# A change to a kernel

A Trainium2 kernel in raw Bass. Each change is traced through the code before it is run; then its result is given, and at the end why.

## The inputs

From the reference program:

~~~python
kernel_name = 'mk_gnn_resnorm_d1_gnn_r64_a62aba'
_drawn_inputs = setup_inputs
def setup_inputs(seed: int=0):
    np.random.seed(seed)
    _w = jnp.asarray
    def _rec_inputs():
        import jax
        import jax.numpy as jnp
        _gk = jax.random.key(seed)
        x = -0.0003713 + 1 * jax.random.normal(jax.random.fold_in(_gk, 1), (100000, 128), jnp.float32)
        src = jax.random.randint(jax.random.fold_in(_gk, 2), (50000,), 0, 100000, jnp.int32)
        dst = jnp.minimum((100000 * jax.random.uniform(jax.random.fold_in(_gk, 3), (50000,)) ** 2.0).astype(jnp.int32), 99999)
        _o = jnp.argsort(dst, stable=True)
        src = src[_o]
        dst = dst[_o]
        edge_attr_64 = 0.000155561 + 1.00019 * jax.random.normal(jax.random.fold_in(_gk, 11), (50000, 64), jnp.float32)
        return (x, src, dst, edge_attr_64)
    x, src, dst, edge_attr_64 = _rec_inputs()
    def _L0_gnn_setup():
        import jax, jax.numpy as jnp
        import numpy as np
        N, E, D, ED = (100000, 9375, 128, 64)
        RMS_EPS = 1.1920929e-07
        DEG_POWER = 0.5
        key = jax.random.key(seed)
        ks = jax.random.split(key, 12)
        s = 0.05
        return {'x': jax.random.normal(ks[0], (N, D), jnp.float32), 'edge_index': jax.random.randint(ks[1], (2, E), 0, N, jnp.int32), 'edge_attr': jax.random.normal(ks[2], (E, ED), jnp.float32), 'W1n': jax.random.normal(ks[3], (D, D), jnp.float32) * s, 'b1n': jnp.zeros((D,), jnp.float32), 'W2n': jax.random.normal(ks[4], (D, D), jnp.float32) * s, 'b2n': jnp.zeros((D,), jnp.float32), 'W1e': jax.random.normal(ks[5], (ED, D), jnp.float32) * s, 'b1e': jnp.zeros((D,), jnp.float32), 'W2e': jax.random.normal(ks[6], (D, D), jnp.float32) * s, 'b2e': jnp.zeros((D,), jnp.float32), 'gin_eps': jnp.float32(0.0), 'rms_w': jnp.ones((D,), jnp.float32)}
    _L0_gnn_all = _L0_gnn_setup()
    _L0_gnn_in = {k: v for k, v in _L0_gnn_all.items() if k in ('W1n', 'b1n', 'W2n', 'b2n', 'W1e', 'b1e', 'W2e', 'b2e', 'gin_eps', 'rms_w')}
    del _L0_gnn_all
    return {'x': x, 'src': src, 'dst': dst, 'edge_attr_64': edge_attr_64, 'L0_gnn_W1n': _L0_gnn_in['W1n'], 'L0_gnn_b1n': _L0_gnn_in['b1n'], 'L0_gnn_W2n': _L0_gnn_in['W2n'], 'L0_gnn_b2n': _L0_gnn_in['b2n'], 'L0_gnn_W1e': _L0_gnn_in['W1e'], 'L0_gnn_b1e': _L0_gnn_in['b1e'], 'L0_gnn_W2e': _L0_gnn_in['W2e'], 'L0_gnn_b2e': _L0_gnn_in['b2e'], 'L0_gnn_gin_eps': _L0_gnn_in['gin_eps'], 'L0_gnn_rms_w': _L0_gnn_in['rms_w']}
def setup_inputs(seed=0):
    import zlib
    import numpy as np
    out = dict(_drawn_inputs(seed))
    spreads = {'L0_gnn_b1n': (0.0, 0.413),
     'L0_gnn_b2n': (0.0, 0.1),
     'L0_gnn_b1e': (0.0, 2.0),
     'L0_gnn_b2e': (0.0, 2.0),
     'L0_gnn_rms_w': (1.0, 0.2)}
    factors = {'edge_attr_64': 6.833, 'L0_gnn_W1e': 6.826, 'L0_gnn_W2e': 5.415}
    for name, (base, spread) in spreads.items():
        noise = np.random.default_rng([zlib.crc32(name.encode()), seed]).standard_normal(out[name].shape)
        drawn = base * np.exp(spread * noise) if base else spread * noise
        out[name] = jnp.asarray(drawn.astype(out[name].dtype))
    for name, factor in factors.items():
        out[name] = (out[name] * factor).astype(out[name].dtype)
    return out
~~~

## The kernel

This version passes the check below. Parts that the changes do not touch are left out, as marked.

~~~python
import concourse.bass as bass
from concourse import mybir
from contextlib import ExitStack
class Count:
    def __init__(self, i, per, base):
        self.i, self.per, self.base = i, per, base
    def __add__(self, k):
        return Count(self.i, self.per, self.base + k)
    def __sub__(self, k):
        return Count(self.i, self.per, self.base - k)
    def __mul__(self, k):
        return Count(self.i, self.per * k, self.base * k)
    def __floordiv__(self, k):
        assert self.per % k == 0
        return Count(self.i, self.per // k, self.base // k)
    def value(self):
        return self.i * self.per + self.base if self.base >= 0 else self.i * self.per - -self.base
def build(nc, x, src, dst, edge_attr, W1n, b1n, W2n, b2n, W1e, b1e, W2e, b2e, gin_eps, rms_w, out):
    f32 = mybir.dt.float32
    bf16 = mybir.dt.bfloat16
    f16 = mybir.dt.float16
    i32 = mybir.dt.int32
    ALU = mybir.AluOpType
    ACT = mybir.ActivationFunctionType
    P = 128
    N, D = x.shape
    E, ED = edge_attr.shape
    RMS_EPS = 1.1920929e-07
    LN_EPS = 1e-05
    TB = 4
    W = TB * P
    TILES = -(-E // P)
    BATCHES = -(-TILES // TB)
    BATCHES += BATCHES % 2
    FULL = E // P
    REST = E - FULL * P
    CH = TB
    assert BATCHES * TB <= CH * P and FULL // P == CH - 1
    NO_NODE = 2 * N
    SKIP = 1000000.0
    HIGH = -(-N // P)
    HIGH += HIGH % 2
    HCH = -(-HIGH // P)
    NPP = N // P
    NREM = N - NPP * P
    BN = 16
    SPB = BN // TB
    BLOCKS = -(-(NPP + 1) // BN)
    LASTC = NPP - (BLOCKS - 1) * BN
    assert 0 < LASTC < BN
    STEPS = SPB * BLOCKS
    XR, AR = 4, 2
    agg_d = nc.dram_tensor("agg_scratch", (N, D), f32)
    tab_d = nc.dram_tensor("rsqrt_degree_scratch", (HCH * P * P, 1), f32)
    seg_d = nc.dram_tensor("segment_number_scratch", (CH * P * P,), bf16)
    agg_rows = agg_d[:, :]
    tab_rows = tab_d[:, :]
    with ExitStack() as ctx:
        def sb(name, shape, dt=f32):
            return ctx.enter_context(nc.sbuf_tensor(name, shape, dt))
        def sem(name):
            return ctx.enter_context(nc.semaphore(name))
        def sems(name, n):
            return [sem(f"{name}{i}") for i in range(n)]
        ident = sb("ident", [P, P])
        iota_i = sb("iota_i", [P, HIGH], i32)
        iota_h = sb("iota_h", [P, HIGH], f16)
        gidx_i = sb("gidx_i", [P, CH, P], i32)
        gidx = sb("gidx", [P, CH, P])
        ones = sb("ones", [P, P])
        ones_b = sb("ones_b", [P, P], bf16)
        on = sb("on", [P, 2, BN, D])
        w1e = sb("w1e", [ED, D])
# ... lines 74 to 86 left out
        def sb(name, shape, dt=f32):
            return early.enter_context(nc.sbuf_tensor(name, shape, dt))
        src_r = sb("src_r", [P, CH, P], i32)
        dst_r = sb("dst_r", [P, CH, P], i32)
        nxt_r = sb("nxt_r", [P, CH, P], i32)
        prv_r = sb("prv_r", [P, CH, P], i32)
        hi_r = sb("hi_r", [P, CH, P], i32)
        lo_r = sb("lo_r", [P, CH, P], i32)
        SRC, SCAT, SEG, RDEG, HI, LO = range(6)
        rows = [sb(f"rows{k}", [P, CH, P]) for k in range(6)]
        cols = [sb(f"cols{k}", [P, CH * P]) for k in range(6)]
        dst_f = sb("dst_f", [P, CH, P])
        nxt_f = sb("nxt_f", [P, CH, P])
        prv_f = sb("prv_f", [P, CH, P])
# ... lines 101 to 106 left out
        oh_hi = sb("oh_hi", [P, 2, TB, HIGH], f16)
        oh_lo = sb("oh_lo", [P, 2, TB, P], f16)
        cnt = sb("cnt", [P, HCH * P])
        tab = sb("tab", [P, HCH * P])
        gat_i = sb("gat_i", [P, 2, TB], i32)
        sca_i = sb("sca_i", [P, 2, TB], i32)
        rdg = sb("rdg", [P, 2, TB])
        ea = sb("ea", [P, 2, TB, ED])
        segq = sb("segq", [P, 2, W], bf16)
        xs = sb("xs", [P, 2, TB, D])
        ds = sb("ds", [P, 2, TB])
        eaT = sb("eaT", [ED, 2, W])
        he = sb("he", [P, 2, W])
        msg = sb("msg", [P, 2, TB, D])
# ... lines 121 to 125 left out
        def sb(name, shape, dt=f32):
            return persistent.enter_context(nc.sbuf_tensor(name, shape, dt))
# ... lines 128 to 145 left out
        ps = [ctx.enter_context(nc.psum_tensor(f"bank{i}", [P, 512], f32)) for i in range(8)]
        zero_set = sem("zero_set")
        consts = sem("consts")
# ... lines 149 to 152 left out
        agg_zeroed = sem("agg_zeroed")
# ... lines 154 to 164 left out
        cols_ready = sem("cols_ready")
        seg_out = sem("seg_out")
        onehot = sem("onehot")
        counted = sem("counted")
        cnt_ready = sem("cnt_ready")
        cnt_turned = sem("cnt_turned")
        tab_inv = sem("tab_inv")
        tab_ready = sem("tab_ready")
        tab_out = sem("tab_out")
        ea_in = sems("ea_in", 2)
        segq_in = sems("segq_in", 2)
        xs_in = sems("xs_in", 2)
        ds_in = sems("ds_in", 2)
        scattered = sems("scattered", 2)
        gidx_ready = sem("gidx_ready")
        sidx_ready = sem("sidx_ready")
# ... lines 181 to 186 left out
        masks_ready = sem("masks_ready")
# ... lines 188 to 211 left out
        sp_passed = sem("sp_passed")
        pool_passed = sem("pool_passed")
# ... lines 214 to 218 left out
        def at(n):
            return n.value() if isinstance(n, Count) else n
        def need(eng, s, value):
            if not (isinstance(value, int) and value <= 0):
                eng.wait_ge(s, at(value))
        def apart(eng, passed):
            eng.sem_inc(passed, 1)
        def run(eng, total, unroll, step, tail=0, head=1, peel=0):
            rounds = total // unroll - peel
            for n in range(head * unroll):
                step(n, n % unroll)
            with eng.Fori(head, rounds) as i:
                for u in range(unroll):
                    step(Count(i, unroll, u), u)
            for n in range(rounds * unroll, total + tail):
                step(n, n % unroll)
        def live(n, total):
            return not isinstance(n, int) or 0 <= n < total
# ... lines 237 to 240 left out
        ZERO_COLS = 2 * BN
        ZERO_DMAS = -(-NPP // ZERO_COLS) + 1
        ROW_DMAS = 13
# ... lines 244 to 263 left out
        def _(sp):
# ... lines 265 to 269 left out
            for o, i in ((w1e[:, :], W1e), (w2e[:, :], W2e), (w1n[:, :], W1n), (w2n[:, :], W2n),
# ... lines 271 to 275 left out
                         (bias_f[:, 1, :], b2n.rearrange("(o d) -> o d", o=1).partition_broadcast(P))):
                sp.dma_start(o, i).then_inc(wts_in, 16)
            sp.wait_ge(rows_ready, 1)
            sp.dma_start(seg_d[:].rearrange("(k p c) -> p k c", p=P, c=P), seg_b[:, :, :]).then_inc(seg_out, 16)
            sp.wait_ge(seg_out, 16)
            def edge_loads(b, u):
                s = u % 2
                need(sp, eaT_done, b - 1)
                apart(sp, sp_passed)
                if isinstance(b, int) and b * W + W > E:
                    whole = FULL - b * TB
                    sp.dma_start(ea[:, s, 0:whole, :],
                                 edge_attr[b * W:FULL * P, :].rearrange("(j p) d -> p j d", p=P)).then_inc(ea_in[s], 16)
                    sp.dma_start(ea[0:REST, s, whole, :], edge_attr[FULL * P:E, :]).then_inc(ea_in[s], 16)
                else:
                    sp.dma_start(ea[:, s, :, :],
                                 edge_attr[bass.ds(at(b * W), W), :].rearrange("(j p) d -> p j d", p=P)).then_inc(ea_in[s], 16)
                need(sp, masks_ready, b - 1)
                apart(sp, sp_passed)
                sp.dma_start(segq[:, s, :],
                             seg_d[bass.ds(at(b * W), W)].rearrange("(o c) -> o c", o=1).partition_broadcast(P)
                             ).then_inc(segq_in[s], 16)
            run(sp, BATCHES, 2, edge_loads, peel=1)
            for s in range(2):
                sp.wait_ge(scattered[s], 16 * TB * (BATCHES // 2))
            def node_block(B, u):
                if live(B, BLOCKS):
# ... lines 303 to 325 left out
        def _(pool):
# ... lines 327 to 331 left out
            pool.affine_select(out=ident[:, :], in_=ident[:, :], compare_op=ALU.not_equal, fill=1.0, base=0,
                               pattern=[[-1, P]], channel_multiplier=1).then_inc(ident_s, 1)
            pool.iota(iota_i[:, :], pattern=[[1, HIGH]], base=0, channel_multiplier=0).then_inc(consts, 1)
            pool.iota(gidx_i[:, :, :], pattern=[[P * P, CH], [1, P]], base=0, channel_multiplier=P).then_inc(consts, 1)
            pool.memset(ones[:, :], 1.0).then_inc(consts, 1)
            pool.memset(ones_b[:, :], 1.0).then_inc(consts, 1)
            pool.memset(cnt[:, :], 0.0).then_inc(consts, 1)
            pool.memset(ea[:, :, :, :], 0.0).then_inc(consts, 1)
            def gathers(b, u):
                s = u % 2
                if live(b, BATCHES):
# ... lines 343 to 346 left out
                        pool.indirect_dma_start(out=xs[:, s, j, :], out_offset=None, in_=x,
                                                in_offset=bass.IndirectOffsetOnAxis(ap=gat_i[:, s, j:j + 1], axis=0)
                                                ).then_inc(xs_in[s], 16)
                    if isinstance(b, int) and b == 0:
                        pool.wait_ge(tab_out, 16)
                    need(pool, masks_ready, b - 1)
                    apart(pool, pool_passed)
                    for j in range(TB):
                        pool.indirect_dma_start(out=ds[:, s, j:j + 1], out_offset=None, in_=tab_rows,
                                                in_offset=bass.IndirectOffsetOnAxis(ap=gat_i[:, s, j:j + 1], axis=0)
                                                ).then_inc(ds_in[s], 16)
                c = b - 2
                if live(c, BATCHES):
                    if isinstance(c, int) and c == 0:
# ... lines 361 to 366 left out
                                                out_offset=bass.IndirectOffsetOnAxis(ap=sca_i[:, s, j:j + 1], axis=0),
                                                in_=scaled[:, s, j, :], in_offset=None,
                                                bounds_check=N - 1, oob_is_err=False).then_inc(scattered[s], 16)
            run(pool, BATCHES, 2, gathers, tail=2)
            def node_step(n, u):
                m, s = n - 5, (u - 5) % 4
                if live(m, STEPS):
                    pool.wait_ge(res_ready, at(m + 1))
                    need(pool, y_ready, m - 3)
                    pool.tensor_tensor(rw[:, s, :, :], res[:, s % 2, :, :],
                                       rms_b[:, :].unsqueeze(1).to_broadcast([P, TB, D]), ALU.mult).then_inc(rw_ready, 1)
                m, s = n - 8, (u - 8) % 4
                if live(m, STEPS):
                    pool.wait_ge(mean_ready, at(m + 1))
                    need(pool, fin_ready, m - 3)
                    pool.tensor_tensor(dev[:, s, :, :], yn[:, s % 2, :, :],
                                       neg_mean[:, s % 2, :].unsqueeze(2).to_broadcast([P, TB, D]),
                                       ALU.add).then_inc(dev_ready, 1)
            run(pool, STEPS, SPB * XR, node_step, tail=8)
        @block.scalar
        def _(act):
# ... lines 388 to 393 left out
            act.dma_start(agg_d[NPP * P:N, :], on[0:NREM, 0, 0, :]).then_inc(agg_zeroed, 16)
            act.wait_ge(len_ready, 1)
            act.activation(rows[RDEG][:, :, :], rows[RDEG][:, :, :], ACT.Sqrt).then_inc(rdeg_ready, 1)
            for k in range(6):
                act.wait_ge(cols_turned, k + 1)
                act.activation(cols[k][:, :], ps[4 + k % 2][:, :], ACT.Copy).then_inc(cols_ready, 1)
            act.wait_ge(tab_inv, 1)
            act.activation(tab[:, :], tab[:, :], ACT.Sqrt).then_inc(tab_ready, 1)
            act.wait_ge(tab_ready, 1)
            act.dma_start(tab_d[:, :].rearrange("(c p l) o -> p c (l o)", p=P, l=P),
                          tab[:, :].rearrange("p (c l) -> p c l", l=P)).then_inc(tab_out, 16)
            def tile_out(b, u, j):
                s = u % 2
                t = b * TB + j
                act.wait_ge(tile_summed, at(t + 1))
                act.activation(sums[:, j % 2, :], ps[6 + j % 2][:, 0:D], ACT.Copy).then_inc(sums_ready, 1)
                if j == 0:
                    act.wait_ge(sidx_ready, at(b + 1))
                    need(act, scattered[s], b // 2 * 16 * TB)
                act.activation(scaled[:, s, j, :], ps[6 + j % 2][:, 0:D], ACT.Copy,
                               scale=rdg[:, s, j:j + 1]).then_inc(scaled_ready, 1)
            def edge_step(b, u):
                s = u % 2
                if live(b, BATCHES):
                    act.wait_ge(eaT_done, at(b + 1))
                    need(act, h_done, b - 1)
                    act.activation(eaT[:, s, :], ps[2][0:ED, :], ACT.Copy).then_inc(eaT_ready, 1)
                if live(b - 1, BATCHES):
                    tile_out(b - 1, u - 1, 0)
                if live(b, BATCHES):
                    act.wait_ge(h_done, at(b + 1))
                    need(act, m_done, b - 1)
                    act.activation(he[:, s, :], ps[3][:, :], ACT.Relu, bias=b1e_c[:, 0:1]).then_inc(h_ready, 1)
                if live(b - 1, BATCHES):
                    for j in range(1, TB):
                        tile_out(b - 1, u - 1, j)
            act.wait_ge(wts_in, 160)
            run(act, BATCHES, 2, edge_step, tail=1)
            def node_step(n, u):
                m, s = n - 6, (u - 6) % 2
                if live(m, STEPS):
                    act.wait_ge(rin_ready, at(m + 1))
                    need(act, y_ready, m - 1)
                    act.activation(rrt[:, s, :], rin[:, s, :], ACT.Sqrt).then_inc(rrt_ready, 1)
                m, s = n - 2, (u - 2) % 2
                if live(m, STEPS):
                    act.wait_ge(cT_done, at(m + 1))
                    need(act, hn_done, m - 1)
                    act.activation(cT[:, s, :], ps[s][:, :], ACT.Copy).then_inc(cT_ready, 1)
                m, s = n - 3, (u - 3) % 2
                if live(m, STEPS):
                    act.wait_ge(hn_done, at(m + 1))
                    need(act, o_done, m - 1)
                    act.activation(hn[:, s, :], ps[2 + s][:, :], ACT.Relu, bias=b1n_c[:, 0:1]).then_inc(hn_ready, 1)
                m, s = n - 11, (u - 11) % 2
                if live(m, STEPS):
                    act.wait_ge(vin_ready, at(m + 1))
                    need(act, fin_ready, m - 1)
                    act.activation(vrt[:, s, :], vin[:, s, :], ACT.Sqrt).then_inc(vrt_ready, 1)
                m, s = n - 5, (u - 5) % 2
                if live(m, STEPS):
                    act.wait_ge(res_ready, at(m + 1))
                    need(act, rin_ready, m - 1)
                    for j in range(TB):
                        last = act.activation(squares[:, s, j, :], res[:, s, j, :], ACT.Square,
                                              accum_out=ssq[:, s, j:j + 1])
                    last.then_inc(ssq_ready, 1)
                m, s = n - 9, (u - 9) % 4
                if live(m, STEPS):
                    act.wait_ge(dev_ready, at(m + 1))
                    need(act, vin_ready, m - 1)
                    for j in range(TB):
                        last = act.activation(squares[:, 2 + s % 2, j, :], dev[:, s, j, :], ACT.Square,
                                              accum_out=var_sum[:, s % 2, j:j + 1])
                    last.then_inc(var_ready, 1)
            run(act, STEPS, SPB * XR, node_step, tail=11)
        @block.vector
        def _(dve):
            done = [0]
            def link(ins):
                done[0] += 1
                ins.then_inc(dchain, 1)
                dve.wait_ge(dchain, done[0])
            dve.wait_ge(consts, 6)
            dve.tensor_copy(iota_h[:, :], iota_i[:, :])
            link(dve.tensor_copy(gidx[:, :, :], gidx_i[:, :, :]))
            dve.wait_ge(rows_in, 16 * (ROW_DMAS + 1))
            dve.tensor_copy(dst_f[:, :, :], dst_r[:, :, :])
            dve.tensor_copy(nxt_f[:, :, :], nxt_r[:, :, :])
            dve.tensor_scalar(hi_r[:, :, :], dst_r[:, :, :], 7, None, ALU.arith_shift_right)
            dve.tensor_scalar(lo_r[:, :, :], dst_r[:, :, :], P - 1, None, ALU.bitwise_and)
            dve.tensor_copy(rows[SRC][:, :, :], src_r[:, :, :])
            link(dve.tensor_copy(prv_f[:, :, :], prv_r[:, :, :]))
            dve.tensor_copy(rows[HI][:, :, :], hi_r[:, :, :])
            dve.tensor_copy(rows[LO][:, :, :], lo_r[:, :, :])
            dve.tensor_tensor(nxt_f[:, :, :], dst_f[:, :, :], nxt_f[:, :, :], ALU.is_equal)
            link(dve.tensor_tensor(new_f[:, :, :], dst_f[:, :, :], prv_f[:, :, :], ALU.not_equal))
            dve.scalar_tensor_tensor(rows[SCAT][:, :, :], nxt_f[:, :, :], SKIP, dst_f[:, :, :], ALU.mult, ALU.add)
            link(dve.scalar_tensor_tensor(fst_f[:, :, :], gidx[:, :, :], 1.0, new_f[:, :, :], ALU.add, ALU.mult))
# ... lines 493 to 526 left out
            for j in range(TB):
                last = dve.tensor_copy(bias[:, :, j, :], bias_s[:, :, :])
            link(last)
            dve.wait_ge(cols_ready, 6)
            def count_step(b, u):
                s = u % 2
                need(dve, counted, b - 1)
                for j in range(TB):
                    dve.tensor_scalar(oh_hi[:, s, j, :], iota_h[:, :], cols[HI][:, bass.ds(at(b * TB + j), 1)], None,
                                      ALU.is_equal)
                    dve.tensor_scalar(oh_lo[:, s, j, :], iota_h[:, 0:P], cols[LO][:, bass.ds(at(b * TB + j), 1)], None,
                                      ALU.is_equal).then_inc(onehot, 1)
            run(dve, BATCHES, 2, count_step)
            dve.wait_ge(counted, BATCHES)
            dve.tensor_copy(cnt[:, 0:512], ps[0][:, :])
            dve.tensor_copy(cnt[:, 512:HIGH], ps[1][:, 0:HIGH - 512]).then_inc(cnt_ready, 1)
            dve.wait_ge(cnt_turned, 1)
            dve.tensor_scalar(tab[:, 0:512], ps[4][:, :], 1.0, None, ALU.max)
            link(dve.tensor_scalar(tab[:, 512:HCH * P], ps[5][:, 0:HCH * P - 512], 1.0, None, ALU.max))
            dve.reciprocal(tab[:, :], tab[:, :]).then_inc(tab_inv, 1)
            def gather_indices(b, u):
                dve.tensor_copy(gat_i[:, u % 2, :], cols[SRC][:, bass.ds(at(b * TB), TB)]).then_inc(gidx_ready, 1)
            def edge_step(b, u):
                s = u % 2
                if live(b + 1, BATCHES):
                    need(dve, xs_in[1 - s], (b + 1) // 2 * 16 * TB)
                    need(dve, ds_in[1 - s], (b + 1) // 2 * 16 * TB)
                    gather_indices(b + 1, u + 1)
                need(dve, scattered[s], b // 2 * 16 * TB)
                dve.tensor_copy(sca_i[:, s, :], cols[SCAT][:, bass.ds(at(b * TB), TB)])
                dve.tensor_copy(rdg[:, s, :], cols[RDEG][:, bass.ds(at(b * TB), TB)]).then_inc(sidx_ready, 1)
                dve.wait_ge(segq_in[s], at((b // 2 + 1) * 16))
                need(dve, tile_summed, (b - 1) * TB)
                dve.tensor_scalar(carry[:, s, :, :].rearrange("p j c -> p (j c)"), segq[:, s, :], 0.0,
                                  ident[:, P - 1:P], ALU.is_equal, ALU.mult)
                dve.wait_ge(ds_in[s], at((b // 2 + 1) * 16 * TB))
                for j in range(TB):
                    last = dve.tensor_scalar(same[:, s, j, :], segq[:, s, j * P:(j + 1) * P],
                                             cols[SEG][:, bass.ds(at(b * TB + j), 1)], ds[:, s, j:j + 1],
                                             ALU.is_equal, ALU.mult)
                last.then_inc(masks_ready, 1)
                dve.wait_ge(xs_in[s], at((b // 2 + 1) * 16 * TB))
                dve.wait_ge(m_done, at(b + 1))
                dve.tensor_tensor(msg[:, s, :, :].rearrange("p j d -> p (j d)"), ps[4 + s][:, :],
                                  xs[:, s, :, :].rearrange("p j d -> p (j d)"), ALU.add).then_inc(msg_ready, 1)
            gather_indices(0, 0)
            run(dve, BATCHES, 2, edge_step, peel=1)
            def node_step(n, u):
                m, s = n - 7, (u - 7) % 4
                if live(m, STEPS):
                    _, xsl, _, h = place(m, u - 7)
                    dve.wait_ge(rrt_ready, at(m + 1))
                    dve.wait_ge(rw_ready, at(m + 1))
                    need(dve, dev_ready, m - 1)
                    for j in range(TB):
                        last = dve.scalar_tensor_tensor(yn[:, s % 2, j, :], rw[:, s, j, :], rrt[:, s % 2, j:j + 1],
                                                        xn[:, xsl, h + j, :], ALU.mult, ALU.add,
                                                        accum_out=ysum[:, s % 2, j:j + 1])
                    last.then_inc(y_ready, 1)
                s = u % 2
                if live(n, STEPS):
                    B, xsl, asl, h = place(n, u)
                    dve.wait_ge(xn_in[xsl], at(block_loads(B, XR)))
                    dve.wait_ge(ag_in[asl], at(block_loads(B, AR)))
                    need(dve, cT_done, n - 1)
                    dve.scalar_tensor_tensor(comb[:, s, :, :], xn[:, xsl, h:h + TB, :], eps1[:, 0:1],
                                             ag[:, asl, h:h + TB, :], ALU.mult, ALU.add).then_inc(comb_ready, 1)
                m, s = n - 7, (u - 7) % 2
                if live(m, STEPS):
                    dve.wait_ge(y_ready, at(m + 1))
                    dve.tensor_scalar(neg_mean[:, s, :], ysum[:, s, :], -1.0 / D, None,
                                      ALU.mult).then_inc(mean_ready, 1)
                m, s = n - 4, (u - 4) % 2
                if live(m, STEPS):
                    _, xsl, _, h = place(m, u - 4)
                    dve.wait_ge(o_done, at(m + 1))
                    need(dve, ssq_ready, m - 1)
                    need(dve, rw_ready, m - 1)
                    dve.tensor_tensor(res[:, s, :, :].rearrange("p j d -> p (j d)"), ps[4 + s][:, :],
                                      xn[:, xsl, h:h + TB, :].rearrange("p j d -> p (j d)"),
                                      ALU.add).then_inc(res_ready, 1)
                m, s = n - 11, (u - 11) % 4
                if live(m, STEPS):
                    B, o, h = m // SPB, ((u - 11) // SPB) % 2, ((u - 11) % SPB) * TB
                    dve.wait_ge(vrt_ready, at(m + 1))
                    if (u - 11) % SPB == 0:
                        need(dve, out_sent[o], B // 2 * 16)
                    dve.tensor_tensor(on[:, o, h:h + TB, :], dev[:, s, :, :],
                                      vrt[:, s % 2, :].unsqueeze(2).to_broadcast([P, TB, D]),
                                      ALU.mult).then_inc(fin_ready, 1)
                m, s = n - 5, (u - 5) % 2
                if live(m, STEPS):
                    dve.wait_ge(ssq_ready, at(m + 1))
                    need(dve, rrt_ready, m - 1)
                    dve.tensor_scalar(rin[:, s, :], ssq[:, s, :], 1.0 / D, RMS_EPS, ALU.mult, ALU.add
                                      ).then_inc(rin_sum, 1)
                    dve.wait_ge(rin_sum, at(m + 1))
                    dve.reciprocal(rin[:, s, :], rin[:, s, :]).then_inc(rin_ready, 1)
                m, s = n - 10, (u - 10) % 2
                if live(m, STEPS):
                    dve.wait_ge(var_ready, at(m + 1))
                    need(dve, vrt_ready, m - 1)
                    dve.tensor_scalar(vin[:, s, :], var_sum[:, s, :], 1.0 / D, LN_EPS, ALU.mult, ALU.add
                                      ).then_inc(vin_sum, 1)
                    dve.wait_ge(vin_sum, at(m + 1))
                    dve.reciprocal(vin[:, s, :], vin[:, s, :]).then_inc(vin_ready, 1)
            run(dve, STEPS, SPB * XR, node_step, tail=11)
        @block.tensor
        def _(pe):
            pe.wait_ge(ident_s, 1)
            pe.wait_ge(consts, 6)
            pe.wait_ge(lasts_ready, 1)
            for k in range(CH):
                last = pe.transpose(ps[4][0:1, k * P:(k + 1) * P], open_col[:, k:k + 1], ident[:, :])
# ... lines 641 to 644 left out
            last.then_inc(open_turned, 1)
            pe.wait_ge(rows_ready, 1)
            pe.wait_ge(rdeg_ready, 1)
            for k in range(6):
                need(pe, cols_ready, k - 1)
                for c in range(CH):
                    last = pe.transpose(ps[4 + k % 2][:, c * P:(c + 1) * P], rows[k][:, c, :], ident[:, :])
                last.then_inc(cols_turned, 1)
            def count_step(b, u):
                s = u % 2
                for j in range(TB):
                    pe.wait_ge(onehot, at(b * TB + j + 1))
                    first = isinstance(b, int) and b == 0 and j == 0
                    end = isinstance(b, int) and b == BATCHES - 1 and j == TB - 1
                    pe.matmul(ps[0][:, :], oh_lo[:, s, j, :], oh_hi[:, s, j, 0:512], start=first, stop=end)
                    last = pe.matmul(ps[1][:, 0:HIGH - 512], oh_lo[:, s, j, :], oh_hi[:, s, j, 512:HIGH],
                                     start=first, stop=end)
                last.then_inc(counted, 1)
            run(pe, BATCHES, 2, count_step, peel=1)
            pe.wait_ge(cnt_ready, 1)
            pe.wait_ge(cols_ready, 6)
            for c in range(HCH):
                last = pe.transpose(ps[4 + c // 4][:, (c % 4) * P:(c % 4 + 1) * P], cnt[:, c * P:(c + 1) * P],
                                    ident[:, :])
            last.then_inc(cnt_turned, 1)
            pe.wait_ge(wts_in, 160)
            pe.wait_ge(tab_inv, 1)
            def tile_sum(b, u, j):
                s = u % 2
                t = b * TB + j
                if j == 0:
                    pe.wait_ge(msg_ready, at(b + 1))
                    pe.wait_ge(masks_ready, at(b + 1))
                need(pe, scaled_ready, t - 1)
                first = isinstance(t, int) and t == 0
                last = pe.matmul(ps[6 + j % 2][:, 0:D], same[:, s, j, :], msg[:, s, j, :], start=True, stop=first)
                if not first:
                    pe.wait_ge(sums_ready, at(t))
                    last = pe.matmul(ps[6 + j % 2][:, 0:D], carry[:, s, j, :], sums[:, (j - 1) % 2, :],
                                     start=False, stop=True)
                last.then_inc(tile_summed, 1)
            def edge_step(b, u):
                s = u % 2
                if live(b, BATCHES):
                    loads = (b // 2 + 1) * 16 + (16 if isinstance(b, int) and b * W + W > E else 0)
                    pe.wait_ge(ea_in[s], at(loads))
                    need(pe, eaT_ready, b)
                    apart(pe, pe_passed)
                    for j in range(TB):
                        last = pe.transpose(ps[2][0:ED, j * P:(j + 1) * P], ea[:, s, j, :], ident[:, :])
                    last.then_inc(eaT_done, 1)
                if live(b - 1, BATCHES):
                    tile_sum(b - 1, u - 1, 0)
                if live(b, BATCHES):
                    pe.wait_ge(eaT_ready, at(b + 1))
                    need(pe, h_ready, b)
                    pe.matmul(ps[3][:, :], w1e[:, :], eaT[:, s, :], start=True, stop=True).then_inc(h_done, 1)
                if live(b - 1, BATCHES):
                    tile_sum(b - 1, u - 1, 1)
                if live(b, BATCHES):
                    need(pe, msg_ready, b - 1)
                    pe.matmul(ps[4 + s][:, :], ones_b[:, :], bias[:, 0, :, :].rearrange("p j d -> p (j d)"),
                              start=True, stop=False)
                    pe.wait_ge(h_ready, at(b + 1))
                    for j in range(TB):
                        last = pe.matmul(ps[4 + s][:, j * P:(j + 1) * P], he[:, s, j * P:(j + 1) * P], w2e[:, :],
                                         start=False, stop=j == TB - 1)
                    last.then_inc(m_done, 1)
                if live(b - 1, BATCHES):
                    tile_sum(b - 1, u - 1, 2)
                    tile_sum(b - 1, u - 1, 3)
            run(pe, BATCHES, 2, edge_step, tail=1, peel=1)
            def node_step(n, u):
                m, s = n - 4, (u - 4) % 2
                if live(m, STEPS):
                    need(pe, res_ready, m - 1)
                    pe.matmul(ps[4 + s][:, :], ones_b[:, :], bias[:, 1, :, :].rearrange("p j d -> p (j d)"),
                              start=True, stop=False)
                    pe.wait_ge(hn_ready, at(m + 1))
                    for j in range(TB):
                        last = pe.matmul(ps[4 + s][:, j * P:(j + 1) * P], hn[:, s, j * P:(j + 1) * P], w2n[:, :],
                                         start=False, stop=j == TB - 1)
                    last.then_inc(o_done, 1)
                m, s = n - 1, (u - 1) % 2
                if live(m, STEPS):
                    pe.wait_ge(comb_ready, at(m + 1))
                    need(pe, cT_ready, m - 1)
                    for j in range(TB):
                        last = pe.transpose(ps[s][:, j * P:(j + 1) * P], comb[:, s, j, :], ident[:, :])
                    last.then_inc(cT_done, 1)
                m, s = n - 2, (u - 2) % 2
                if live(m, STEPS):
                    pe.wait_ge(cT_ready, at(m + 1))
                    need(pe, hn_ready, m - 1)
                    pe.matmul(ps[2 + s][:, :], w1n[:, :], cT[:, s, :], start=True, stop=True).then_inc(hn_done, 1)
            run(pe, STEPS, SPB * XR, node_step, tail=4)
_INS = ['x', 'src', 'dst', 'edge_attr_64', 'L0_gnn_W1n', 'L0_gnn_b1n', 'L0_gnn_W2n', 'L0_gnn_b2n', 'L0_gnn_W1e',
        'L0_gnn_b1e', 'L0_gnn_W2e', 'L0_gnn_b2e', 'L0_gnn_gin_eps', 'L0_gnn_rms_w']
def kernel(**inputs):
# ... lines 744 to 749 left out
    for name in _INS:
# ... lines 751 to 753 left out
        args.append(nc.dram_tensor(f"in_{name}", a.shape, _mybir.dt.from_np(a.dtype), kind="ExternalInput").ap())
    out = nc.dram_tensor("out_0", arrays["in_x"].shape, _mybir.dt.float32, kind="ExternalOutput").ap()
# ... lines 756 to 759 left out
~~~

## The check

Each version is built for the chip and then run in the instruction-level simulator with its race detector on. The run must end, and the outputs must be finite and agree with the reference within bounds. A version can fail by a data race, a semaphore race, a deadlock, NaN or inf, wrong values, a read of memory that it has not written, or a refusal by the build. The simulator fills memory that was never written with NaN and refuses most reads of bytes that still belong to an earlier tile.

## Change 1, to the kernel above

~~~diff
--- before.py
+++ after.py
@@ -41,6 +41,8 @@
     HIGH = -(-N // P)
     HIGH += HIGH % 2
     HCH = -(-HIGH // P)
+    DIGIT = 2048
+    assert E < 65504
     NPP = N // P
     NREM = N - NPP * P
     BN = 16
@@ -51,10 +53,9 @@
     STEPS = SPB * BLOCKS
     XR, AR = 4, 2
     agg_d = nc.dram_tensor("agg_scratch", (N, D), f32)
-    tab_d = nc.dram_tensor("rsqrt_degree_scratch", (HCH * P * P, 1), f32)
+    high_d = nc.dram_tensor("src_high_scratch", (CH * P * P,), f16)
     seg_d = nc.dram_tensor("segment_number_scratch", (CH * P * P,), bf16)
     agg_rows = agg_d[:, :]
-    tab_rows = tab_d[:, :]
     with ExitStack() as ctx:
         def sb(name, shape, dt=f32):
             return ctx.enter_context(nc.sbuf_tensor(name, shape, dt))
@@ -67,6 +68,8 @@
         iota_h = sb("iota_h", [P, HIGH], f16)
         gidx_i = sb("gidx_i", [P, CH, P], i32)
         gidx = sb("gidx", [P, CH, P])
+        high_i = sb("high_i", [P, HCH], i32)
+        high_no = sb("high_no", [P, HCH])
         ones = sb("ones", [P, P])
         ones_b = sb("ones_b", [P, P], bf16)
         on = sb("on", [P, 2, BN, D])
@@ -92,9 +95,13 @@
         prv_r = sb("prv_r", [P, CH, P], i32)
         hi_r = sb("hi_r", [P, CH, P], i32)
         lo_r = sb("lo_r", [P, CH, P], i32)
-        SRC, SCAT, SEG, RDEG, HI, LO = range(6)
-        rows = [sb(f"rows{k}", [P, CH, P]) for k in range(6)]
-        cols = [sb(f"cols{k}", [P, CH * P]) for k in range(6)]
+        src_hi_r = sb("src_hi_r", [P, CH, P], i32)
+        src_lo_r = sb("src_lo_r", [P, CH, P], i32)
+        HI, LO, SRC, SCAT, SEG, RDEG, SRC_LO = range(7)
+        COLS = 7
+        rows = [sb(f"rows{k}", [P, CH, P]) for k in range(COLS)]
+        cols = [sb(f"cols{k}", [P, CH * P]) for k in range(COLS)]
+        high_b = sb("high_b", [P, CH, P], f16)
         dst_f = sb("dst_f", [P, CH, P])
         nxt_f = sb("nxt_f", [P, CH, P])
         prv_f = sb("prv_f", [P, CH, P])
@@ -107,13 +114,19 @@
         oh_hi = sb("oh_hi", [P, 2, TB, HIGH], f16)
         oh_lo = sb("oh_lo", [P, 2, TB, P], f16)
         cnt = sb("cnt", [P, HCH * P])
-        tab = sb("tab", [P, HCH * P])
+        cnt_i = sb("cnt_i", [P, HCH * P], i32)
+        digit_i = sb("digit_i", [P, 2, HCH * P], i32)
+        digits = sb("digits", [P, 2, HCH * P], f16)
         gat_i = sb("gat_i", [P, 2, TB], i32)
         sca_i = sb("sca_i", [P, 2, TB], i32)
         rdg = sb("rdg", [P, 2, TB])
         ea = sb("ea", [P, 2, TB, ED])
         segq = sb("segq", [P, 2, W], bf16)
         xs = sb("xs", [P, 2, TB, D])
+        highq = sb("highq", [P, 2, W], f16)
+        picks = sb("picks", [P, 2, HCH, W], f16)
+        picked = sb("picked", [P, 2, TB, P])
+        deg = sb("deg", [P, 2, TB])
         ds = sb("ds", [P, 2, TB])
         eaT = sb("eaT", [ED, 2, W])
         he = sb("he", [P, 2, W])
@@ -168,13 +181,18 @@
         counted = sem("counted")
         cnt_ready = sem("cnt_ready")
         cnt_turned = sem("cnt_turned")
-        tab_inv = sem("tab_inv")
-        tab_ready = sem("tab_ready")
-        tab_out = sem("tab_out")
+        digits_ready = sem("digits_ready")
+        high_out = sem("high_out")
         ea_in = sems("ea_in", 2)
         segq_in = sems("segq_in", 2)
         xs_in = sems("xs_in", 2)
-        ds_in = sems("ds_in", 2)
+        highq_in = sems("highq_in", 2)
+        picks_ready = sem("picks_ready")
+        counts_picked = sem("counts_picked")
+        deg_picked = sem("deg_picked")
+        deg_floored = sem("deg_floored")
+        deg_ready = sem("deg_ready")
+        ds_ready = sem("ds_ready")
         scattered = sems("scattered", 2)
         gidx_ready = sem("gidx_ready")
         sidx_ready = sem("sidx_ready")
@@ -277,7 +295,15 @@
                 sp.dma_start(o, i).then_inc(wts_in, 16)
             sp.wait_ge(rows_ready, 1)
             sp.dma_start(seg_d[:].rearrange("(k p c) -> p k c", p=P, c=P), seg_b[:, :, :]).then_inc(seg_out, 16)
+            sp.dma_start(high_d[:].rearrange("(k p c) -> p k c", p=P, c=P), high_b[:, :, :]).then_inc(high_out, 16)
             sp.wait_ge(seg_out, 16)
+            sp.wait_ge(high_out, 16)
+            def high_load(b, s):
+                need(sp, picks_ready, b - 1)
+                apart(sp, sp_passed)
+                sp.dma_start(highq[:, s, :],
+                             high_d[bass.ds(at(b * W), W)].rearrange("(o c) -> o c", o=1).partition_broadcast(P)
+                             ).then_inc(highq_in[s], 16)
             def edge_loads(b, u):
                 s = u % 2
                 need(sp, eaT_done, b - 1)
@@ -295,7 +321,11 @@
                 sp.dma_start(segq[:, s, :],
                              seg_d[bass.ds(at(b * W), W)].rearrange("(o c) -> o c", o=1).partition_broadcast(P)
                              ).then_inc(segq_in[s], 16)
-            run(sp, BATCHES, 2, edge_loads, peel=1)
+                if live(b + 2, BATCHES):
+                    high_load(b + 2, s)
+            for b in range(2):
+                high_load(b, b)
+            run(sp, BATCHES, 2, edge_loads, peel=2)
             for s in range(2):
                 sp.wait_ge(scattered[s], 16 * TB * (BATCHES // 2))
             def node_block(B, u):
@@ -333,6 +363,7 @@
                                pattern=[[-1, P]], channel_multiplier=1).then_inc(ident_s, 1)
             pool.iota(iota_i[:, :], pattern=[[1, HIGH]], base=0, channel_multiplier=0).then_inc(consts, 1)
             pool.iota(gidx_i[:, :, :], pattern=[[P * P, CH], [1, P]], base=0, channel_multiplier=P).then_inc(consts, 1)
+            pool.iota(high_i[:, :], pattern=[[P, HCH]], base=0, channel_multiplier=1).then_inc(consts, 1)
             pool.memset(ones[:, :], 1.0).then_inc(consts, 1)
             pool.memset(ones_b[:, :], 1.0).then_inc(consts, 1)
             pool.memset(cnt[:, :], 0.0).then_inc(consts, 1)
@@ -347,14 +378,6 @@
                         pool.indirect_dma_start(out=xs[:, s, j, :], out_offset=None, in_=x,
                                                 in_offset=bass.IndirectOffsetOnAxis(ap=gat_i[:, s, j:j + 1], axis=0)
                                                 ).then_inc(xs_in[s], 16)
-                    if isinstance(b, int) and b == 0:
-                        pool.wait_ge(tab_out, 16)
-                    need(pool, masks_ready, b - 1)
-                    apart(pool, pool_passed)
-                    for j in range(TB):
-                        pool.indirect_dma_start(out=ds[:, s, j:j + 1], out_offset=None, in_=tab_rows,
-                                                in_offset=bass.IndirectOffsetOnAxis(ap=gat_i[:, s, j:j + 1], axis=0)
-                                                ).then_inc(ds_in[s], 16)
                 c = b - 2
                 if live(c, BATCHES):
                     if isinstance(c, int) and c == 0:
@@ -394,14 +417,9 @@
             act.dma_start(agg_d[NPP * P:N, :], on[0:NREM, 0, 0, :]).then_inc(agg_zeroed, 16)
             act.wait_ge(len_ready, 1)
             act.activation(rows[RDEG][:, :, :], rows[RDEG][:, :, :], ACT.Sqrt).then_inc(rdeg_ready, 1)
-            for k in range(6):
+            for k in range(COLS):
                 act.wait_ge(cols_turned, k + 1)
                 act.activation(cols[k][:, :], ps[4 + k % 2][:, :], ACT.Copy).then_inc(cols_ready, 1)
-            act.wait_ge(tab_inv, 1)
-            act.activation(tab[:, :], tab[:, :], ACT.Sqrt).then_inc(tab_ready, 1)
-            act.wait_ge(tab_ready, 1)
-            act.dma_start(tab_d[:, :].rearrange("(c p l) o -> p c (l o)", p=P, l=P),
-                          tab[:, :].rearrange("p (c l) -> p c l", l=P)).then_inc(tab_out, 16)
             def tile_out(b, u, j):
                 s = u % 2
                 t = b * TB + j
@@ -427,8 +445,15 @@
                 if live(b - 1, BATCHES):
                     for j in range(1, TB):
                         tile_out(b - 1, u - 1, j)
+                if live(b + 1, BATCHES):
+                    root_of_degrees(b + 1, 1 - s)
+            def root_of_degrees(b, s):
+                act.wait_ge(deg_ready, at(b + 1))
+                need(act, masks_ready, b - 1)
+                act.activation(ds[:, s, :], deg[:, s, :], ACT.Sqrt).then_inc(ds_ready, 1)
             act.wait_ge(wts_in, 160)
-            run(act, BATCHES, 2, edge_step, tail=1)
+            root_of_degrees(0, 0)
+            run(act, BATCHES, 2, edge_step, tail=1, peel=1)
             def node_step(n, u):
                 m, s = n - 6, (u - 6) % 2
                 if live(m, STEPS):
@@ -474,18 +499,23 @@
                 done[0] += 1
                 ins.then_inc(dchain, 1)
                 dve.wait_ge(dchain, done[0])
-            dve.wait_ge(consts, 6)
+            dve.wait_ge(consts, 7)
             dve.tensor_copy(iota_h[:, :], iota_i[:, :])
+            dve.tensor_copy(high_no[:, :], high_i[:, :])
             link(dve.tensor_copy(gidx[:, :, :], gidx_i[:, :, :]))
             dve.wait_ge(rows_in, 16 * (ROW_DMAS + 1))
             dve.tensor_copy(dst_f[:, :, :], dst_r[:, :, :])
             dve.tensor_copy(nxt_f[:, :, :], nxt_r[:, :, :])
             dve.tensor_scalar(hi_r[:, :, :], dst_r[:, :, :], 7, None, ALU.arith_shift_right)
             dve.tensor_scalar(lo_r[:, :, :], dst_r[:, :, :], P - 1, None, ALU.bitwise_and)
+            dve.tensor_scalar(src_hi_r[:, :, :], src_r[:, :, :], 7, None, ALU.arith_shift_right)
+            dve.tensor_scalar(src_lo_r[:, :, :], src_r[:, :, :], P - 1, None, ALU.bitwise_and)
             dve.tensor_copy(rows[SRC][:, :, :], src_r[:, :, :])
             link(dve.tensor_copy(prv_f[:, :, :], prv_r[:, :, :]))
             dve.tensor_copy(rows[HI][:, :, :], hi_r[:, :, :])
             dve.tensor_copy(rows[LO][:, :, :], lo_r[:, :, :])
+            dve.tensor_copy(rows[SRC_LO][:, :, :], src_lo_r[:, :, :])
+            dve.tensor_copy(high_b[:, :, :], src_hi_r[:, :, :])
             dve.tensor_tensor(nxt_f[:, :, :], dst_f[:, :, :], nxt_f[:, :, :], ALU.is_equal)
             link(dve.tensor_tensor(new_f[:, :, :], dst_f[:, :, :], prv_f[:, :, :], ALU.not_equal))
             dve.scalar_tensor_tensor(rows[SCAT][:, :, :], nxt_f[:, :, :], SKIP, dst_f[:, :, :], ALU.mult, ALU.add)
@@ -527,7 +557,7 @@
             for j in range(TB):
                 last = dve.tensor_copy(bias[:, :, j, :], bias_s[:, :, :])
             link(last)
-            dve.wait_ge(cols_ready, 6)
+            dve.wait_ge(cols_ready, COLS)
             def count_step(b, u):
                 s = u % 2
                 need(dve, counted, b - 1)
@@ -541,16 +571,36 @@
             dve.tensor_copy(cnt[:, 0:512], ps[0][:, :])
             dve.tensor_copy(cnt[:, 512:HIGH], ps[1][:, 0:HIGH - 512]).then_inc(cnt_ready, 1)
             dve.wait_ge(cnt_turned, 1)
-            dve.tensor_scalar(tab[:, 0:512], ps[4][:, :], 1.0, None, ALU.max)
-            link(dve.tensor_scalar(tab[:, 512:HCH * P], ps[5][:, 0:HCH * P - 512], 1.0, None, ALU.max))
-            dve.reciprocal(tab[:, :], tab[:, :]).then_inc(tab_inv, 1)
+            dve.tensor_copy(cnt_i[:, 0:512], ps[4][:, :])
+            link(dve.tensor_copy(cnt_i[:, 512:HCH * P], ps[5][:, 0:HCH * P - 512]))
+            dve.tensor_scalar(digit_i[:, 0, :], cnt_i[:, :], DIGIT - 1, None, ALU.bitwise_and)
+            link(dve.tensor_scalar(digit_i[:, 1, :], cnt_i[:, :], 65536 - DIGIT, None, ALU.bitwise_and))
+            dve.tensor_copy(digits[:, :, :], digit_i[:, :, :]).then_inc(digits_ready, 1)
             def gather_indices(b, u):
                 dve.tensor_copy(gat_i[:, u % 2, :], cols[SRC][:, bass.ds(at(b * TB), TB)]).then_inc(gidx_ready, 1)
+            def pick_columns(b, s):
+                dve.wait_ge(highq_in[s], at((b // 2 + 1) * 16))
+                need(dve, counts_picked, b - 1)
+                for c in range(HCH):
+                    last = dve.tensor_scalar(picks[:, s, c, :], highq[:, s, :], high_no[:, c:c + 1], None, ALU.is_equal)
+                last.then_inc(picks_ready, 1)
+            def degrees(b, s):
+                dve.wait_ge(counts_picked, at(b + 1))
+                need(dve, ds_ready, b - 1)
+                for j in range(TB):
+                    last = dve.scalar_tensor_tensor(picked[:, s, j, :], iota_h[:, 0:P],
+                                                    cols[SRC_LO][:, bass.ds(at(b * TB + j), 1)],
+                                                    ps[s][:, j * P:(j + 1) * P], ALU.is_equal, ALU.mult,
+                                                    accum_out=deg[:, s, j:j + 1])
+                last.then_inc(deg_picked, 1)
+                dve.wait_ge(deg_picked, at(b + 1))
+                dve.tensor_scalar(deg[:, s, :], deg[:, s, :], 1.0, None, ALU.max).then_inc(deg_floored, 1)
+                dve.wait_ge(deg_floored, at(b + 1))
+                dve.reciprocal(deg[:, s, :], deg[:, s, :]).then_inc(deg_ready, 1)
             def edge_step(b, u):
                 s = u % 2
                 if live(b + 1, BATCHES):
                     need(dve, xs_in[1 - s], (b + 1) // 2 * 16 * TB)
-                    need(dve, ds_in[1 - s], (b + 1) // 2 * 16 * TB)
                     gather_indices(b + 1, u + 1)
                 need(dve, scattered[s], b // 2 * 16 * TB)
                 dve.tensor_copy(sca_i[:, s, :], cols[SCAT][:, bass.ds(at(b * TB), TB)])
@@ -559,17 +609,24 @@
                 need(dve, tile_summed, (b - 1) * TB)
                 dve.tensor_scalar(carry[:, s, :, :].rearrange("p j c -> p (j c)"), segq[:, s, :], 0.0,
                                   ident[:, P - 1:P], ALU.is_equal, ALU.mult)
-                dve.wait_ge(ds_in[s], at((b // 2 + 1) * 16 * TB))
+                dve.wait_ge(ds_ready, at(b + 1))
                 for j in range(TB):
                     last = dve.tensor_scalar(same[:, s, j, :], segq[:, s, j * P:(j + 1) * P],
                                              cols[SEG][:, bass.ds(at(b * TB + j), 1)], ds[:, s, j:j + 1],
                                              ALU.is_equal, ALU.mult)
                 last.then_inc(masks_ready, 1)
+                if live(b + 2, BATCHES):
+                    pick_columns(b + 2, s)
                 dve.wait_ge(xs_in[s], at((b // 2 + 1) * 16 * TB))
                 dve.wait_ge(m_done, at(b + 1))
                 dve.tensor_tensor(msg[:, s, :, :].rearrange("p j d -> p (j d)"), ps[4 + s][:, :],
                                   xs[:, s, :, :].rearrange("p j d -> p (j d)"), ALU.add).then_inc(msg_ready, 1)
+                if live(b + 1, BATCHES):
+                    degrees(b + 1, 1 - s)
             gather_indices(0, 0)
+            for b in range(2):
+                pick_columns(b, b)
+            degrees(0, 0)
             run(dve, BATCHES, 2, edge_step, peel=1)
             def node_step(n, u):
                 m, s = n - 7, (u - 7) % 4
@@ -634,7 +691,7 @@
         @block.tensor
         def _(pe):
             pe.wait_ge(ident_s, 1)
-            pe.wait_ge(consts, 6)
+            pe.wait_ge(consts, 7)
             pe.wait_ge(lasts_ready, 1)
             for k in range(CH):
                 last = pe.transpose(ps[4][0:1, k * P:(k + 1) * P], open_col[:, k:k + 1], ident[:, :])
@@ -645,7 +702,7 @@
             last.then_inc(open_turned, 1)
             pe.wait_ge(rows_ready, 1)
             pe.wait_ge(rdeg_ready, 1)
-            for k in range(6):
+            for k in range(COLS):
                 need(pe, cols_ready, k - 1)
                 for c in range(CH):
                     last = pe.transpose(ps[4 + k % 2][:, c * P:(c + 1) * P], rows[k][:, c, :], ident[:, :])
@@ -662,13 +719,24 @@
                 last.then_inc(counted, 1)
             run(pe, BATCHES, 2, count_step, peel=1)
             pe.wait_ge(cnt_ready, 1)
-            pe.wait_ge(cols_ready, 6)
+            pe.wait_ge(cols_ready, COLS)
             for c in range(HCH):
                 last = pe.transpose(ps[4 + c // 4][:, (c % 4) * P:(c % 4 + 1) * P], cnt[:, c * P:(c + 1) * P],
                                     ident[:, :])
             last.then_inc(cnt_turned, 1)
             pe.wait_ge(wts_in, 160)
-            pe.wait_ge(tab_inv, 1)
+            pe.wait_ge(digits_ready, 1)
+            def pick_counts(b, s, j):
+                if j == 0:
+                    pe.wait_ge(picks_ready, at(b + 1))
+                    need(pe, deg_picked, b - 1)
+                for c in range(HCH):
+                    for d in range(2):
+                        last = pe.matmul(ps[s][:, j * P:(j + 1) * P], picks[:, s, c, j * P:(j + 1) * P],
+                                         digits[:, d, c * P:(c + 1) * P], start=c + d == 0,
+                                         stop=c == HCH - 1 and d == 1)
+                if j == TB - 1:
+                    last.then_inc(counts_picked, 1)
             def tile_sum(b, u, j):
                 s = u % 2
                 t = b * TB + j
@@ -695,12 +763,16 @@
                     last.then_inc(eaT_done, 1)
                 if live(b - 1, BATCHES):
                     tile_sum(b - 1, u - 1, 0)
+                if live(b + 1, BATCHES):
+                    pick_counts(b + 1, 1 - s, 0)
                 if live(b, BATCHES):
                     pe.wait_ge(eaT_ready, at(b + 1))
                     need(pe, h_ready, b)
                     pe.matmul(ps[3][:, :], w1e[:, :], eaT[:, s, :], start=True, stop=True).then_inc(h_done, 1)
                 if live(b - 1, BATCHES):
                     tile_sum(b - 1, u - 1, 1)
+                if live(b + 1, BATCHES):
+                    pick_counts(b + 1, 1 - s, 1)
                 if live(b, BATCHES):
                     need(pe, msg_ready, b - 1)
                     pe.matmul(ps[4 + s][:, :], ones_b[:, :], bias[:, 0, :, :].rearrange("p j d -> p (j d)"),
@@ -712,7 +784,14 @@
                     last.then_inc(m_done, 1)
                 if live(b - 1, BATCHES):
                     tile_sum(b - 1, u - 1, 2)
+                if live(b + 1, BATCHES):
+                    pick_counts(b + 1, 1 - s, 2)
+                if live(b - 1, BATCHES):
                     tile_sum(b - 1, u - 1, 3)
+                if live(b + 1, BATCHES):
+                    pick_counts(b + 1, 1 - s, 3)
+            for j in range(TB):
+                pick_counts(0, 0, j)
             run(pe, BATCHES, 2, edge_step, tail=1, peel=1)
             def node_step(n, u):
                 m, s = n - 4, (u - 4) % 2
~~~

### Trace

1. The diff, in order.
   - Constants: adds DIGIT=2048 and the assert E<65504.
   - DRAM: `tab_d` becomes `high_d` (f16, 65536 elements).
   - SBUF: adds high_i, high_no, src_hi_r, src_lo_r, a seventh rows/cols pair, high_b, cnt_i, digit_i, digits, highq, picks, picked and deg; drops tab.
   - Semaphores: tab_inv, tab_ready, tab_out and ds_in go; ten handles come.
   - sp: stores high_b, adds high_load, peel=2.
   - pool: one more iota on `consts`; the ds gathers and their two waits go.
   - act: COLS evacuations; root_of_degrees writes ds; peel=1.
   - dve: consts 7, digits, pick_columns, degrees.
   - pe: consts 7, COLS transposes, pick_counts into ps[0]/ps[1].

2. Sizes. E=50000 gives TILES=391, BATCHES=98, FULL=390. HIGH=782, HCH=7, HCH*P=896, CH*P=512.

3. Does the arithmetic rebuild the degree table? Counts land as ps[0/1][lo, hi], and transposing cnt gives `cnt_i[hi%128, c*128+lo]`. The iota `pattern=[[P, HCH]], channel_multiplier=1` gives high_no[p,c]=128c+p. So picks[p, c, edge] is one exactly where src>>7 equals 128c+p, and the product over p leaves row (edge), column lo = the count of node hi*128+lo. The `is_equal`, `mult` with SRC_LO keeps one column. Source highs reach 781, exact in f16. Digit 0 is at most 2047; digit 1 uses mask 63488 and yields multiples of 2048 up to 49152. Both are exact in f16, and PSUM adds in fp32. cnt columns 782..895 are zeros from the pool memset. The values agree with the old table.

4. Does `accum_out` sum when op1 is mult? The printed code uses `accum_out` with op1=add only. The Trainium skill describes an accumulator output without giving its reduction for this instruction. A sum over the row is the plain reading; a product would make every degree 1. This is the residual doubt.

5. Operands. degrees reads iota_h (SBUF f16), a [P,1] f32 SBUF scalar and ps[s], so one PSUM input, within the limit of one that the Trainium skill's PSUM page states. picked and deg are f32 in SBUF. All starts are partition 0, one quadrant. The matmul pairs f16 picks [128,128] with f16 digits [128,128], output 128 f32 columns, inside one bank. The mask uses i32 with an integer immediate.

6. PSUM groups: does start=True for j=1 damage j=0? By the PSUM page, the clear touches bits over the bank, not data. Group j has issued all 14 matmuls before j+1 begins, and PE completes them in program order, so no later accumulation needs j's bits. Columns are disjoint. Harmless.

7. Constants semaphore. Increments: iota_i, gidx_i, high_i, ones, ones_b, cnt, ea = 7; the dve and pe waits are both 7. sp's ea load follows `rows_ready`, raised downstream of dve's wait. high_i is read by dve after 7. high_no is copied before a link.

8. high_b: src_hi_r is written before `link(dve.tensor_copy(prv_f...` and read after it. Later links precede the store's `rows_ready` wait on the sp side; the line raising rows_ready is left out. sp waits high_out 16 before reading high_d. Every highq element comes from a full 65536-element store; the last load ends at 50176.

9. highq slots. high_load(0), (1) go free. edge_loads(0) calls high_load(2,0), waiting picks_ready>=1, that is batch 0 read. In general need b-1 is batch b-2 read. pick_columns(2) waits highq_in[0]>=32, and at most one load per semaphore is in flight since the previous one was consumed.

10. Loop bounds. sp peel=2: rounds 47, Count n=2..93, so b+2 reaches 95; ints 94,95 load 96,97; 96,97 stop. dve peel=1: Count 2..95, b+2 reaches 97; int 96 asks 98 and is skipped. act and pe: Count up to 95, b+1=96; int 96 does 97; int 97 skips. Each of 98 batches has exactly one high_load, pick_columns, pick_counts, degrees and root. sp's partial batch stays at int 97 (whole=2).

11. Deadlock at the start? dve: gather_indices(0), pick_columns(0), (1), degrees(0). These need high_load (sp, no dve edge work) and PE's prologue pick_counts(0), needing picks_ready 1 and digits_ready. act's root(0) needs deg_ready 1. All clear. PE step 0 does pick_counts(1) on picks_ready 2, already made before degrees(0).

12. Deadlock at a middle batch, b=10? dve step 10 waits ds_ready 11, made by act at the end of step 9, after deg_ready 11 from dve step 9, after counts_picked 11 from PE step 9. pick_columns(12) needs counts_picked 11, already there, and highq from sp edge_loads(10), which waits picks_ready 11, from dve step 8. msg waits m_done 11; PE step 10 first does tile_sum(9,0) and pick_counts(11, j=0,1), needing picks_ready 12 (dve step 9) and deg_picked 10 (dve step 8). h_ready 11 comes in act step 10 before its root(11). degrees(11) waits counts_picked 12, behind tile_sum(9,3), fed by act step 10's tile_out before root(11). tile_out's scattered need is batch 7, scaled in act step 8. No cycle. At b=97 there is no next batch, so nothing waits beyond 98.

13. Slot reuse. picks: counts_picked>=b-1. ps[s]: deg_picked>=b-1 at j==0 means batch b-2 was read; degrees reads only after all four j. deg: ds_ready>=b-1. ds: masks_ready>=b-1. Each names batch b-2, matching two slots. In-place deg updates wait deg_picked and deg_floored, so the VectorE same-engine read-after-write warning is met.

14. Bank users. ps[0]/ps[1] counts: dve's copies precede cnt_ready, awaited by PE. ps[4] after the seventh evacuation: PE waits cols_ready 7 before cnt transposes; dve's ps[4]/ps[5] reads are linked before digits_ready, awaited before edge matmuls. Node transposes into ps[0] wait comb_ready, issued after the last degrees finished through deg_ready.

15. Removed pool waits: tab_out guarded tab_d, now gone; masks_ready guarded ds, now in root_of_degrees. gat_i is rewritten after xs_in[1-s], its only remaining reader. The xs guard and rest of gathers are partly left out.

16. Space grows by about 40 KiB per partition, chiefly picks 14336, digit_i 7168, picked 4096. The printed earlier tensors come to roughly 110 KiB plus a modest unseen part, against about 208 KiB usable; the exact total cannot be formed. Early buffers overlapped by later ones are all consumed upstream of the scatters sp waits for.

17. Weighing: nothing traced fails. The riskiest new access is PE writing ps[s] for batch b+1 while dve reads degrees, closed by `need(pe, deg_picked, b - 1)` and counts_picked. The accumulator's reduction and unseen space remain as doubts. The forecast is a pass.

Verdict before the run: it passes the check (chance of passing: 86 in 100).

### Result

The version failed with a data race.

~~~text
RaceCondition: Single-core race (core 0)
WRITE(agg_scratch) without proper synchronization with prior op WRITE(agg_scratch) that updates agg_zeroed to 16, but this WRITE only waited on agg_zeroed >= 0. Both are SDMA packets (numbered per (queue, engine) ring, over the whole run, in the order their producers registered them): prior is packets on HWDGE queue of Activation (qActDynamicHW) engines 0,1,2,3,4,5,6,7,8,9,10,11,12,13,14,15 (#0 on engine 0); current is packet #13 on SWDGE queue 0 (qPoolDynamic) engine 2: different DMA queues, and nothing but a waited semaphore orders packets across queues. Remedy: wait the earlier DMA's semaph [cut]
Prior Instruction I-767 : ACT DMACopy wait:S[zero_set]>=1 out=[dt.float32@agg_scratch_set:[[99968, 128], [1, 4096]]] in=[dt.float32@on_set:[[4096, 128], [1, 4096]]] queue=qActDynamicHW mode=Copy oob_is_err=True cce_op=AluOpType.bypass single_packet=False ant_dge_precooked=True  update:S[agg_zeroed]+=16
Current Instruction I-399 :  PL DMACopy out=[dt.float32@agg_scratch_set:[[128, 100000], [1, 128]]] in=[dt.float32@scaled_set+128:[[1024, 128], [1, 128]], dt.int32@sca_i_set+1:[[8, 128], [1, 1]], R[Pool_val_99999_397]] queue=qPoolDynamic mode=Copy oob_is_err=False cce_op=AluOpType.bypass single_packet=False ant_dge_precooked=False  update:S[scattered0]+=16
~~~

## Trying a fix

I-767 is an ACT DMA that zeroes 32 node columns (4096 elements, pitch 99968) of `agg_scratch` and brings `agg_zeroed` to 16. I-399 is Pool's scatter for `j` = 1, slot 0, with no wait on that semaphore; the remedy is cut. In `gathers`, the guard `isinstance(c, int) and c == 0` never holds: `head=1` makes only b = 0 and 1 ints, so c = 0 first comes as a `Count` inside the loop. Its left-out body is likely the zeroing wait. Pool's removed `tab_out` wait hid this: ACT issued the table store after the zeroing DMAs, and each engine's strongly ordered increment follows that engine's earlier writes. Removing that wait set the race off. Pool must wait for every zeroing DMA before its first scatter. The unrolled b = 1 step suits: it is outside the loop and follows the first gathers. The other printed int tests are reached.

~~~diff
--- before.py
+++ after.py
@@ -379,4 +379,6 @@
                                                 in_offset=bass.IndirectOffsetOnAxis(ap=gat_i[:, s, j:j + 1], axis=0)
                                                 ).then_inc(xs_in[s], 16)
+                if isinstance(b, int) and b == 1:
+                    pool.wait_ge(agg_zeroed, 16 * ZERO_DMAS)
                 c = b - 2
                 if live(c, BATCHES):
~~~

`ZERO_DMAS` is 25 strips plus the printed remainder, so Pool waits for 416 before any scatter. The node loads follow through `scattered`. ACT issues the zeroing before its edge work and needs no gather for it, so no cycle appears. The strip loop is left out, so 416 is likely rather than seen; a smaller total would deadlock. A second fault, in the accumulator's reduction or another order that `tab_out` carried, could still show. A pass is expected. Chance of passing: 86 in 100.

The patched version passed the check.

The run confirms that waiting for 416 before the first scatter removes the race and that the count is reached; it was not run on a chip. The try's guess at the left-out strip loop is thereby borne out as far as at least 416 increments. The patch cures the fault. Batch 2's gathers of `x` also stand behind the zeroing. The dead guard stays and could be removed. Its body is left out of the print, so that it held this wait remains a guess, which the run does not test.

## Why change 1 failed

The message and the Trainium skill's DMA page give the rule: only a waited semaphore orders DMAs on different queues. Before the change the same page's strongly ordered increments did it, since the table store ran on all 16 engines. Waiting for `scaled_ready` orders ACT's instructions, not its DMA's landing.

On a chip nothing orders the two, and they can meet: the first strip clears rows 0 to 31 among others, and batch 0's sorted targets lie in about rows 0 to 10. Damage there is not run and not settled.

The trace in hindsight. Step 15 is false: "tab_out guarded tab_d, now gone". It assumed that a wait protects only the buffer of the DMA that raises it. The removed store stood on ACT's queue after `act.dma_start(agg_d[NPP * P:N, :], on[0:NREM, 0, 0, :]).then_inc(agg_zeroed, 16)`, so waiting for it covered the zeroing too.

No step asked what now orders the scatters after `agg_zeroed`. Step 10 ran the loops of sp, dve, act and pe by hand, but not pool's. Running `gathers` for n=0,1 and then the first `Count` would have shown c=0 never arriving as an integer.

Step 12 treated the scatters only as a source of `scattered`, and step 17's "nothing traced fails" rested on these gaps. The doubt of step 4 about the accumulator, and that of step 16 about space, are removed by the patched version, which keeps both and passes.

To carry over. When a change deletes a DMA and the wait on it, check what else that wait also covered, earlier DMAs on the same queue included. Run any `isinstance(c, int) and c == 0` guard through the loop's head to see whether it is ever emitted.
